# Reordered tensor-engine work in the layer-0 edge chunk, with filler matmuls added to keep the array busy

A Trainium2 kernel in raw Bass, reviewed for correctness before it was run.

## The reference

~~~python
import numpy as np
import jax
import jax.numpy as jnp
def _softmax(x, axis=-1):
    return jax.nn.softmax(x, axis=axis)
def _gelu(x):
    return jax.nn.gelu(x, approximate=True)
def _silu(x):
    return jax.nn.silu(x)
def _sigmoid(x):
    return jax.nn.sigmoid(x)
def _layernorm(x, axis=-1, eps=1e-05):
    m = jnp.mean(x, axis=axis, keepdims=True)
    v = jnp.var(x, axis=axis, keepdims=True)
    return (x - m) / jnp.sqrt(v + eps)
def _scatter_add(tgt, idx, src, axis=0):
    return tgt.at[idx].add(src)
def _segment_sum(src, seg, n):
    return jax.ops.segment_sum(src, seg, n)
kernel_name = 'mk_gnn_preln_d2_gnn_r8_87165e'
def setup_inputs(seed: int=0):
    np.random.seed(seed)
    _w = jnp.asarray
    def _rec_inputs():
        import jax
        import jax.numpy as jnp
        _gk = jax.random.key(seed)
        x = -0.0001006 + 1 * jax.random.normal(jax.random.fold_in(_gk, 1), (6250, 96), jnp.float32)
        src = jax.random.randint(jax.random.fold_in(_gk, 2), (200000,), 0, 6250, jnp.int32)
        dst = jnp.minimum((6250 * jax.random.uniform(jax.random.fold_in(_gk, 3), (200000,)) ** 2.0).astype(jnp.int32), 49999)
        _o = jnp.argsort(dst, stable=True)
        src = src[_o]
        dst = dst[_o]
        edge_attr_96 = 5.93493e-05 + 1.00006 * jax.random.normal(jax.random.fold_in(_gk, 12), (200000, 96), jnp.float32)
        return (x, src, dst, edge_attr_96)
    x, src, dst, edge_attr_96 = _rec_inputs()
    def _L0_gnn_setup():
        import jax, jax.numpy as jnp
        import numpy as np
        N_NODES = 6250
        N_EDGES = 100000
        NIN = 96
        NOUT = 96
        key = jax.random.key(seed)
        ks = jax.random.split(key, 10)
        s = 1.0 / np.sqrt(NIN)
        so = 1.0 / np.sqrt(NOUT)
        return {'x': jax.random.normal(ks[0], (N_NODES, NIN), dtype=jnp.float32), 'edge_index': jax.random.randint(ks[1], (2, N_EDGES), 0, N_NODES, dtype=jnp.int64), 'edge_attr': jax.random.normal(ks[2], (N_EDGES, NIN), dtype=jnp.float32), 'W_edge': jax.random.uniform(ks[3], (NIN, NIN), jnp.float32, -s, s), 'b_edge': jax.random.uniform(ks[4], (NIN,), jnp.float32, -s, s), 'eps': jnp.zeros((), dtype=jnp.float32), 'W1': jax.random.uniform(ks[5], (NOUT, NIN), jnp.float32, -s, s), 'b1': jax.random.uniform(ks[6], (NOUT,), jnp.float32, -s, s), 'W2': jax.random.uniform(ks[7], (NOUT, NOUT), jnp.float32, -so, so), 'b2': jax.random.uniform(ks[8], (NOUT,), jnp.float32, -so, so)}
    _L0_gnn_all = _L0_gnn_setup()
    _L0_gnn_in = {k: v for k, v in _L0_gnn_all.items() if k in ('W_edge', 'b_edge', 'eps', 'W1', 'b1', 'W2', 'b2')}
    del _L0_gnn_all
    def _L1_gnn_setup():
        import jax, jax.numpy as jnp
        import numpy as np
        EPS = 1e-07
        BETA = 1.0
        key = jax.random.key(seed)
        k1, k2, k3, k4 = jax.random.split(key, 4)
        N, E, D_IN, D_OUT = (6250, 100000, 96, 96)
        feat = jax.random.normal(k1, (N, D_IN), dtype=jnp.float32)
        src = jax.random.randint(k2, (E,), 0, N, dtype=jnp.int32)
        dst = jax.random.randint(k3, (E,), 0, N, dtype=jnp.int32)
        W = jax.random.normal(k4, (D_IN, D_OUT), dtype=jnp.float32) / np.sqrt(D_IN)
        b = jnp.zeros((D_OUT,), dtype=jnp.float32)
        return {'feat': feat, 'src': src, 'dst': dst, 'W': W, 'b': b}
    _L1_gnn_all = _L1_gnn_setup()
    _L1_gnn_in = {k: v for k, v in _L1_gnn_all.items() if k in ('W', 'b')}
    del _L1_gnn_all
    return {'x': x, 'src': src, 'dst': dst, 'edge_attr_96': edge_attr_96, 'L0_gnn_W_edge': _L0_gnn_in['W_edge'], 'L0_gnn_b_edge': _L0_gnn_in['b_edge'], 'L0_gnn_eps': _L0_gnn_in['eps'], 'L0_gnn_W1': _L0_gnn_in['W1'], 'L0_gnn_b1': _L0_gnn_in['b1'], 'L0_gnn_W2': _L0_gnn_in['W2'], 'L0_gnn_b2': _L0_gnn_in['b2'], 'L1_gnn_W': _L1_gnn_in['W'], 'L1_gnn_b': _L1_gnn_in['b']}
def reference(x, src, dst, edge_attr_96, L0_gnn_W_edge, L0_gnn_b_edge, L0_gnn_eps, L0_gnn_W1, L0_gnn_b1, L0_gnn_W2, L0_gnn_b2, L1_gnn_W, L1_gnn_b):
    import jax
    import jax.numpy as jnp
    def _L0_gnn_ref(x, edge_index, edge_attr, W_edge, b_edge, eps, W1, b1, W2, b2):
        import jax, jax.numpy as jnp
        import numpy as np
        N_NODES = 6250
        N_EDGES = 100000
        NIN = 96
        NOUT = 96
        ea = edge_attr @ W_edge.T + b_edge
        src, dst = (edge_index[0], edge_index[1])
        msg = jax.nn.relu(x[src] + ea)
        aggr = jax.ops.segment_sum(msg, dst, num_segments=N_NODES)
        h = (1.0 + eps) * x + aggr
        h = jax.nn.relu(h @ W1.T + b1)
        return h @ W2.T + b2
    def _L1_gnn_ref(feat, src, dst, W, b):
        import jax, jax.numpy as jnp
        import numpy as np
        EPS = 1e-07
        BETA = 1.0
        N = feat.shape[0]
        m = jax.nn.relu(feat[src]) + EPS
        logits = BETA * m
        seg_max = jax.ops.segment_max(logits, dst, num_segments=N)
        ex = jnp.exp(logits - seg_max[dst])
        denom = jax.ops.segment_sum(ex, dst, num_segments=N)
        a = ex / denom[dst]
        msg = jax.ops.segment_sum(a * m, dst, num_segments=N)
        feats = feat + msg
        return feats @ W + b
    edge_index = jnp.stack([src, dst])
    h = jnp.maximum(_layernorm(x, axis=-1), 0.0)
    x = x + _L0_gnn_ref(h, edge_index, edge_attr_96, L0_gnn_W_edge, L0_gnn_b_edge, L0_gnn_eps, L0_gnn_W1, L0_gnn_b1, L0_gnn_W2, L0_gnn_b2)
    h = jnp.maximum(_layernorm(x, axis=-1), 0.0)
    x = x + _L1_gnn_ref(h, src, dst, L1_gnn_W, L1_gnn_b)
    return x
_drawn_inputs = setup_inputs
def setup_inputs(seed=0):
    import zlib
    import numpy as np
    out = dict(_drawn_inputs(seed))
    spreads = {'L1_gnn_b': (0.0, 0.434)}
    factors = {'L0_gnn_b1': 8.0, 'L0_gnn_b2': 4.791}
    for name, (base, spread) in spreads.items():
        noise = np.random.default_rng([zlib.crc32(name.encode()), seed]).standard_normal(out[name].shape)
        drawn = base * np.exp(spread * noise) if base else spread * noise
        out[name] = jnp.asarray(drawn.astype(out[name].dtype))
    for name, factor in factors.items():
        out[name] = (out[name] * factor).astype(out[name].dtype)
    return out
~~~

## The kernel before

This version passed the check below.

Parts that the change does not touch are left out, as marked.

~~~python
from contextlib import ExitStack
import math
import numpy as np
import concourse.bass as bass
from concourse import mybir
F32 = mybir.dt.float32
F16 = mybir.dt.float16
I16 = mybir.dt.int16
I32 = mybir.dt.int32
ALU = mybir.AluOpType
ACT = mybir.ActivationFunctionType
AX = mybir.AxisListType
P = 128
N = 6250
E = 200000
D = 96
NP = 125
NJ = N // NP
LN_EPS = 1e-5
MSG_EPS = 1e-7
T = 8
CE = T * P
T_END = -(-E // P) % T
NS = 4
RS = 8
IS = 16
NC = -(-E // (CE * NS)) * NS
HC = NC // 2
WIN = 128
WIN_LOG2 = 7
WN = 8
WC = WN * NJ
NB = -(-N // P)
BW = P // WN
BU = 6
FEAT = 5760
DB = 36
GB = NB - DB
FETCH = [20, 20, 20, 19, 19, 19, 19, 19, 18, 18, 18, 18, 15]
FETCH_AT = [sum(FETCH[:g]) for g in range(GB + 1)]
LEAD = 6
ORDER = []
# ... lines 43 to 46 left out
EPAD = P * max(FETCH)
NE = 4
HIGH_ON_ACT = (2, 4)
NW2 = 2
NWIN = NB * BW
NPAD = NB * P - 1
NW = NPAD + 1 + WIN
MAXWIN = NW // WIN + 1
NT = NC * T
QT = -(-NT // P)
SC = 12
NSTEP = NC * SC
assert NSTEP > NT + NWIN - 1
GS = 3
GC = SC // GS
CB = 4
PW = 2
NPAIR = NWIN // PW
PB = CB // PW
OB = 4
SB = 392
assert NPAIR == SB and NPAIR % OB == 0
KEPT = DB * BW // PW
assert KEPT % OB == 0
MW = 20
assert MW >= SC + GC + 2
MS = 5
LO_SCALE = 2048.0
P_SCALE = 0.25
COUNT_MAX = 2048.0
JG = 5
NG = NJ // JG
UC = 250
UP = UC // NJ
HB = 4
TH = T // 2
NU = 5
UN = NJ // NU
AU = 7
EVEN = NP // 16 * 16
def gnn_kernel(nc, x, src, dst, tile_src, tile_dst, edge_t, edge_ends, w_edge_t, b_edge, eps,
               w1_t, b1, w2_t, b2, wg, bg, out):
    table0 = nc.dram_tensor("table0", (N, D), F32, kind="Internal").ap()
    table1 = nc.dram_tensor("table1", (N, 2 * D), F32, kind="Internal").ap()
    residual = nc.dram_tensor("residual", (N, D), F32, kind="Internal").ap()
    counts = nc.dram_tensor("counts", (P, NWIN, WC), F16, kind="Internal").ap()
    with ExitStack() as ctx:
        def sb(name, shape, dt=F32):
            return ctx.enter_context(nc.sbuf_tensor(name, shape, dt))
        def sem(name):
            return ctx.enter_context(nc.semaphore(name))
# ... lines 98 to 103 left out
        rows_buf = sb("rows_buf", [P, BW * WC])
        onehot = sb("onehot", [P, 2, T, WIN])
        onehot_x = sb("onehot_x", [P, T, WIN])
        index = sb("index", [P, IS, T], I32)
        dstf = sb("dstf", [P, NC * T])
        first_bc = sb("first_bc", [P, NC])
        rel_x = sb("rel_x", [P, T])
        win_step = sb("win_step", [P, MAXWIN])
        iota_w = sb("iota_w", [P, WIN])
        iota_c = sb("iota_c", [P, WC], I16)
        ident = sb("ident", [P, P])
        upper = sb("upper", [P, P])
        ones = sb("ones", [P, P])
        ones16 = sb("ones16", [P, P], F16)
        zeros = sb("zeros", [P, WC])
# ... lines 119 to 123 left out
        span = sb("span", [P, 2, NC])
        ends = sb("ends", [HC, 2, 2])
        dspan = sb("dspan", [HC, 2])
        ispan = sb("ispan", [HC, 2], I32)
# ... lines 128 to 184 left out
        step_tile = zone[:, NS * CE:NS * CE + NSTEP]
        flat_hot = onehot[:, :, :, :].rearrange("p a b c -> p (a b c)")
        iota_s = flat_hot[:, 0:NSTEP // 2].bitcast(I16)
        neg_win = flat_hot[:, NSTEP // 2:NSTEP // 2 + SB]
# ... lines 189 to 196 left out
        HJ = NJ // 2
# ... lines 198 to 204 left out
        fetch_hot = [buf.bitcast(F16)[:, 0:max(FETCH) * P].rearrange("p (k n) -> p k n", n=P)
                     for buf in (onehot[:, :, :, :].rearrange("p a b c -> p (a b c)"), dstf[:, :])]
        blocks = [buf.bitcast(F16) for buf in (planes[:, NJ * 2 * D:NJ * 2 * D + BW * WC // 2],
                                               rows_buf[:, 0:BW * WC // 2], rows_buf[:, BW * WC // 2:])]
        ps = ctx.enter_context(nc.psum_tensor("ps", [P, 8, 512], F32))
        ea_ps = ps[:, 0:2, 0:TH * D]
        sum_ps = [ps[0:D, 2 + k, 0:2 * WIN] for k in range(2)]
        count_ps = ps[:, 4:4 + CB, :].rearrange("p b c -> p (b c)")
        iota_ps = [ps[:, 2 + k, 2 * WIN:3 * WIN] for k in range(2)]
        x_in = [sem(f"x_in{u}") for u in range(NU)]
        filled = sem("filled")
# ... lines 216 to 270 left out
        onehot_done = sem("onehot_done")
        sum_done = sem("sum_done")
        acc_done = sem("acc_done")
        layer_summed = sem("layer_summed")
# ... lines 275 to 455 left out
        def _(pool):
            nc.gpsimd.iota(iota_d[:, :], pattern=[[1, P]], base=0, channel_multiplier=-1).then_inc(iota_ready, 1)
            nc.gpsimd.iota(iota_i[:, :], pattern=[[1, P]], base=0, channel_multiplier=0).then_inc(iota_ready, 1)
            nc.gpsimd.iota(iota_ti[:, :], pattern=[[P, QT]], base=0, channel_multiplier=1).then_inc(iota_ready, 1)
            nc.gpsimd.iota(step_i[:, :], pattern=[[WIN, MAXWIN]], base=WIN,
                           channel_multiplier=0).then_inc(iota_ready, 1)
            nc.gpsimd.memset(ones[:, :], 1.0).then_inc(filled, 1)
            nc.gpsimd.memset(ones16[:, :], 1.0).then_inc(filled, 1)
            nc.gpsimd.iota(iota_s, pattern=[[1, NSTEP]], base=0, channel_multiplier=0,
                           allow_small_or_imprecise_dtypes=True).then_inc(iota_ready, 1)
            nc.gpsimd.iota(iota_c[:, :], pattern=[[1, WC]], base=0, channel_multiplier=0,
                           allow_small_or_imprecise_dtypes=True).then_inc(iota_ready, 1)
            nc.gpsimd.memset(zeros[:, :], 0.0).then_inc(filled, 1)
            pool.wait_ge(filled, 3)
# ... lines 470 to 491 left out
            with pool.If(fast_of(pool) < 1):
# ... lines 493 to 495 left out
                with pool.Fori(0, NC // NS) as i:
                    for u in range(NS):
                        pool.wait_ge(sum_done, i * NS + (u + NC + 2))
                        pool.wait_ge(x_index[u // 2], (i + 1) * 16)
                        pool.sem_inc(gathers_begun, 1)
# ... lines 501 to 507 left out
                        pool.wait_ge(block_ps, 2 + ORDER.index(DB + g - 2) + 1)
                    gather(fetched[g % 2], weighted, fetch_ends[:, 0, FETCH_AT[g]:FETCH_AT[g + 1]], fetched_in[g % 2], FETCH[g])
            pool.end_ifs()
        @block.tensor
        def _(pe):
            pe.sem_inc(sum_done, NS)
            pe.sem_inc(step_done, SC)
            pe.sem_inc(mask_used, MS)
            pe.sem_inc(block_ps, 2)
            def transposes(layer):
                for g in range(NG):
                    pe.wait_ge(features, layer * NU + g * JG // UN + 1)
                    if layer == 0 and (g + 1) * JG % UN == 0:
                        pe.wait_ge(more_features, g * JG // UN + 1)
                    if g >= 2:
                        pe.wait_ge(turned_out, layer * NG + g - 1)
                    for k in range(JG):
                        last = nc.tensor.transpose(
                            ps[0:D, 2 * (g % 2) + k // 4, (k % 4) * P:(k % 4) * P + NP],
                            hs[:, g * JG + k, :], ident[0:NP, 0:NP])
                    last.then_inc(turned, 1)
            def sums(layer, u, into, hot, tiles=range(T)):
                values = (msg[:, u % 2], rows_x[:, u])[layer]
                for part in range(layer + 1):
                    for t in tiles:
                        last = nc.tensor.matmul(into[:, part * WIN:(part + 1) * WIN],
                                                values[:, t, part * D:(part + 1) * D],
                                                hot[:, t, :], start=(t == 0), stop=(t == T - 1))
                return last
            def more_sums(layer, u, more_of, before_of):
                with pe.If(more_of > 0):
                    with pe.Fori(0, more_of) as k:
                        pe.wait_ge(x_onehot[layer], before_of + k + 1)
                        sums(layer, u, sum_ps[u % 2], onehot_x[:, :, :]).then_inc(x_sum[layer], 1)
            def edge_linear(u, half):
                for t in range(half * TH, (half + 1) * TH):
                    last = nc.tensor.matmul(ea_ps[:, half, (t % TH) * D:(t % TH + 1) * D],
                                            edges[:, u, t * P:(t + 1) * P], wet[:, :], start=True, stop=True)
                return last
            def count_checks(g):
                if g == 0:
                    pe.wait_ge(bad_ready, 3)
                    nc.tensor.transpose(ps[0:1, 6, 0:P], bad[:, 2:3], ident[:, :])
                    nc.tensor.matmul(ps[0:1, 6, P:P + NB], ones[:, 0:1], in_block[:, :], start=True, stop=True)
                    nc.tensor.matmul(ps[0:NB, 7, 0:1], in_block[:, :], ones[:, 0:1], start=True, stop=True).then_inc(bad_ps, 1)
                if g == 3:
                    pe.wait_ge(edges_moved, 1)
                    nc.tensor.matmul(ps[0:1, 5, 0:NB], block_edges[:, :], upper[0:NB, 0:NB], start=True, stop=True
                                     ).then_inc(starts_ps, 1)
            def node_layer(ready, n_ready, inputs, weight, layer):
                pe.wait_ge(ready, n_ready)
                for g in range(NG):
                    if g >= 4:
                        pe.wait_ge(node_out, layer * NG + g - 3)
                    for k in range(JG):
                        last = nc.tensor.matmul(ps[0:NP, g % 4, k * D:(k + 1) * D],
                                                inputs[:, g * JG + k, :], weight[:, :],
                                                start=True, stop=True)
                    last.then_inc(node_ps, 1)
                    if layer == 0:
                        count_checks(g)
            pe.wait_ge(const_ready, 1)
            pe.wait_ge(filled, 4)
            pe.wait_ge(span_ready, 1)
            for q in range(2):
                for half in range(2):
                    last = nc.tensor.transpose(ps[0:HC, 6, (2 * q + half) * P:(2 * q + half + 1) * P],
                                               span[:, q, half * HC:(half + 1) * HC], ident[:, :])
            last.then_inc(span_turned, 1)
            transposes(0)
            pe.wait_ge(windows_ready, 1)
            for half in range(2):
                nc.tensor.matmul(ps[0:1, 7, half * HC:(half + 1) * HC], ends[:, 0, half:half + 1],
                                 ident[0:HC, 0:HC], start=True, stop=True)
                nc.tensor.matmul(ps[0:1, 7, NC + half * HC:NC + (half + 1) * HC], more[:, half:half + 1],
                                 ident[0:HC, 0:HC], start=True, stop=True)
            nc.tensor.matmul(ps[0:1, 5, 0:HC], more[:, 0:1], upper[0:HC, 0:HC], start=True, stop=True)
            nc.tensor.matmul(ps[0:1, 5, HC:NC], more[:, 0:1], ones[0:HC, 0:HC], start=True, stop=False)
            nc.tensor.matmul(ps[0:1, 5, HC:NC], more[:, 1:2], upper[0:HC, 0:HC], start=False, stop=True)
            nc.tensor.matmul(ps[:, 4, 0:NC], ones[0:HC, :], diag[:, :, :].rearrange("p a b -> p (a b)"),
                             start=True, stop=True).then_inc(meta_ps, 1)
            pe.wait_ge(most_ready, 1)
            nc.tensor.matmul(ps[:, 6, P:P + QT], after, tstat[:, 1, :], start=True, stop=True)
            nc.tensor.matmul(ps[:, 6, 2 * P:2 * P + QT], corner, tstat[:, 1, :], start=True, stop=True
                             ).then_inc(before_ps, 1)
            pe.wait_ge(bad_ready, 1)
            nc.tensor.matmul(ps[:, 6, 0:1], ones[:, :], bad[:, 0:1], start=True, stop=True).then_inc(bad_ps, 1)
            pe.wait_ge(turned_out, NG)
            pe.wait_ge(tail_out, 5)
            done = 0
            for b in range(NSTEP // SB):
                groups = tile_groups(b)
                for q in groups:
                    done += 1
                    pe.wait_ge(mask_ready, done)
                    last = nc.tensor.matmul(ps[:, b, 0:SB], ones16[:, :], masks[:, (done - 1) % MS, :],
                                            start=(q == groups[0]), stop=(q == groups[-1]))
                    last.then_inc(mask_used, 1)
                pe.wait_ge(mask_used, MS + done)
                pe.sem_inc(tile_ps, 1)
            for q in range(QT):
                done += 1
                pe.wait_ge(mask_ready, done)
                last = nc.tensor.matmul(ps[:, 6, 0:NPAIR], ones16[:, :], masks[:, (done - 1) % MS, :],
                                        start=(q == 0), stop=(q == QT - 1))
                last.then_inc(mask_used, 1)
            pe.wait_ge(mask_used, MS + done)
            pe.sem_inc(ready_ps, 1)
            for b in range(NSTEP // SB):
                groups = tile_groups(b)
                pe.wait_ge(part_out, b + 1)
                pe.wait_ge(part_cast, 3)
                if b >= 2:
                    pe.wait_ge(row_out, b - 1)
                for q in groups:
                    done += 1
                    pe.wait_ge(mask_ready, done)
                    for k in range(3):
                        last = nc.tensor.matmul(ps[:, 3 * (b % 2) + k, 0:SB], parts[:, k, q, :],
                                                masks[:, (done - 1) % MS, :],
                                                start=(q == groups[0]), stop=(q == groups[-1]))
                    last.then_inc(mask_used, 1)
                pe.wait_ge(mask_used, MS + done)
                pe.sem_inc(part_ps, 1)
            pe.wait_ge(w_in, 16 * 9)
            pe.wait_ge(part_out, 2 + NSTEP // SB)
            pe.wait_ge(row_out, NSTEP // SB)
            for k in range(CB):
                last = nc.tensor.matmul(ps[:, 4 + k, 0:WC], ones16[:, :], zeros[:, 0:WC // 2].bitcast(F16),
                                        start=True, stop=False, skip_group_check=True)
            last.then_inc(first_clear, 1)
            pe.wait_ge(edges_in[0], 16)
            pe.wait_ge(filled, 5)
            edge_linear(0, 0)
            edge_linear(0, 1).then_inc(ea_done, 1)
            pe.wait_ge(meta_ready, 1)
            def count_steps(c, u, g, banks, free):
                pe.wait_ge(pair_done, c * GC + (g + 1))
                pe.wait_ge(cleared, free)
                for k in range(GS):
                    nc.tensor.matmul(count_ps[:, bass.ds(banks[k], WC)], row_hot[:, u % 2, g * GS + k, :],
                                     pair_hot[:, g * GS + k, :], start=False, stop=False,
                                     skip_group_check=True).then_inc(step_done, 1)
            def steps_of(c):
                values = load(pe, flat_meta, c * MW, SC + GC + 2,
                              [(CB - 1) * 512] * SC + [NPAIR] * GC + [MAXWIN, NC * MAXWIN])
                free = [at_least_zero(pe, values[SC + g], NPAIR) for g in range(GC)]
                more_of, before_of = values[SC + GC:]
                return ([(values[g * GS:(g + 1) * GS], free[g]) for g in range(GC)],
                        [more_of, at_least_zero(pe, before_of, NC * MAXWIN)])
            def chunk(i, u, ends=False):
                c = i * NS + u
                v = (u + 1) % NS
                steps, more_at = steps_of(c)
                pe.wait_ge(row_done, c + 1)
                count_steps(c, u, 0, *steps[0])
                pe.wait_ge(msg_done, c + 1)
                pe.wait_ge(edges_in[v // 2], (i + (1 if v else 2)) * 16)
                edge_linear(v, 0)
                count_steps(c, u, 1, *steps[1])
                edge_linear(v, 1).then_inc(ea_done, 1)
                pe.wait_ge(onehot_done, c + 1)
                pe.wait_ge(acc_done, c + 1)
                sums(0, u, sum_ps[u % 2], onehot[:, u % 2], range(0, TH))
                count_steps(c, u, 2, *steps[2])
                sums(0, u, sum_ps[u % 2], onehot[:, u % 2], range(TH, T)).then_inc(sum_done, 1)
                if ends:
                    more_sums(0, u, *more_at)
                    last_sums(c + 1, u + 1)
                count_steps(c, u, 3, *steps[3])
                if not ends:
                    more_sums(0, u, *more_at)
            def last_sums(c, u):
                pe.wait_ge(msg_done, c + 1)
                pe.wait_ge(onehot_done, c + 1)
                pe.wait_ge(acc_done, c + 1)
                for t in range(T_END):
                    last = nc.tensor.matmul(sum_ps[u % 2][:, 0:WIN], msg[:, u % 2, t, :], onehot[:, u % 2, t, :],
                                            start=(t == 0), stop=(t == T_END - 1))
                last.then_inc(sum_done, 1)
                more_of, before_of = load(pe, flat_tail, (c + 1) * 3, 2, [MAXWIN, NC * MAXWIN])
                more_sums(0, u, more_of, at_least_zero(pe, before_of, NC * MAXWIN))
            with pe.Fori(0, NC // NS - 1) as i:
                for u in range(NS):
                    chunk(i, u)
            for u in range(NS - 1):
                chunk(NC // NS - 1, u, u == NS - 2)
            last_steps, _ = steps_of(NC - 1)
            pe.wait_ge(row_done, NC)
            pe.wait_ge(layer_summed, 1)
            for k in range(N // UC):
                if k >= HB:
                    pe.wait_ge(hidden_out, k - HB + 1)
                nc.tensor.matmul(ps[0:D, k % HB, 0:UC], w1s[:, :], acc[:, 0, k * UC:(k + 1) * UC],
                                 start=True, stop=True).then_inc(hidden_ps, 1)
                if k % HB == HB - 1 and k // HB < GC:
                    count_steps(NC - 1, NS - 1, k // HB, *last_steps[k // HB])
            node_layer(hidden_out, N // UC, uT.rearrange("f (j p) -> f j p", j=NJ), w2s, 0)
            with pe.If(fast_of(pe) > 0):
                pe.wait_ge(node_out, NG)
                def block_sums(s, b):
                    pe.wait_ge(block_in[b % 3], (b // 3 + 1) * 16)
                    pe.wait_ge(soft_done, s + 1)
                    for j in range(NJ):
                        last = nc.tensor.matmul(
                            ps[:, s % 2, 0:4 * D], blocks[b % 3][0:NP].rearrange("p (d j) -> p j d", j=NJ)[:, j, :],
                            table16[0:NP, j, :], start=(j == 0), stop=(j == NJ - 1))
                    last.then_inc(block_ps, 1)
                def fetched_sums(s, g):
                    pe.wait_ge(fetched_in[g % 2], fetched_before(g + 2))
                    pe.wait_ge(fetch_hot_done, g + 1)
                    pe.wait_ge(soft_done, s + 1)
                    for k in range(FETCH[g]):
                        last = nc.tensor.matmul(ps[:, s % 2, 0:4 * D], fetch_hot[g % 2][:, k, :],
                                                fetched[g % 2][:, k, :], start=(k == 0), stop=(k == FETCH[g] - 1))
                    last.then_inc(block_ps, 1)
                def turn(b, u):
                    pe.wait_ge(soft_done, b + 3)
                    pe.wait_ge(soft_added, b + 1)
                    nc.tensor.transpose(ps[0:D, 2 + u % 2, 0:P], soft[:, u % 2, 3, 0:D], ident[:, :]
                                        ).then_inc(soft_turned, 1)
                def finish(b, u):
                    pe.wait_ge(soft_added, b + 3)
                    pe.wait_ge(final_ready, b + 1)
                    nc.tensor.matmul(ps[:, 4 + u % 2, 0:D], node_t[0:D + 1, u % 2, :], wgs[:, :],
                                     start=True, stop=True).then_inc(final_ps, 1)
                for b in range(2):
                    pe.wait_ge(block_in[b], 16)
                for u in range(NU):
                    wait_high(pe, u)
                    pe.wait_ge(exp_low, u + 1)
                    pe.wait_ge(weighted_high, u + 1)
                    pe.wait_ge(parts_ready, u + 1)
                    for b in range(2):
                        for j in range(u * UN, (u + 1) * UN):
                            last = nc.tensor.matmul(
                                ps[:, b, 0:4 * D], blocks[b][0:NP].rearrange("p (d j) -> p j d", j=NJ)[:, j, :],
                                table16[0:NP, j, :], start=(j == 0), stop=(j == NJ - 1))
                        if u == NU - 1:
                            last.then_inc(block_ps, 1)
                turn(0, 0)
                for s in range(2, NB):
                    if ORDER[s] < DB:
                        block_sums(s, ORDER[s])
                    else:
                        fetched_sums(s, ORDER[s] - DB)
                    turn(s - 1, s - 1)
                    finish(s - 2, s - 2)
                turn(NB - 1, NB - 1)
                finish(NB - 2, NB - 2)
                finish(NB - 1, NB - 1)
            with pe.Else():
                pe.wait_ge(node_out, NG)
                transposes(1)
                with pe.Fori(0, NC // NS) as i:
                    for u in range(NS):
                        c = i * NS + u
                        more_of, before_of = load(pe, flat_tail, c * 3 + 3, 2, [MAXWIN, NC * MAXWIN])
                        before_of = at_least_zero(pe, before_of, NC * MAXWIN)
                        pe.wait_ge(x_rows[u], (i + 1) * (16 * T))
                        pe.wait_ge(onehot_done, c + (1 + NC))
                        pe.wait_ge(acc_done, c + (1 + NC))
                        sums(1, u, sum_ps[u % 2], onehot[:, u % 2]).then_inc(sum_done, 1)
                        more_sums(1, u, more_of, before_of)
                pe.wait_ge(ones_ready, 1)
                node_layer(update_ready, 1, by_column(h1t[:, 0:N]), wgs, 1)
            pe.end_ifs()
        @block.scalar
        def _(act):
            act.sem_inc(cleared, PB)
            for u in range(OB):
                act.sem_inc(stored[u], 16)
            def deviation_of(layer, u):
                act.wait_ge(variance, layer * NU + u + 1)
                nc.scalar.activation(deviations[:, units[u]], mean_var[:, units[u], 1], ACT.Sqrt,
                                     bias=ln_eps[0:NP, 0:1]).then_inc(deviation, 1)
            def feature(layer, u):
                act.wait_ge(scaled, layer * NU + u + 1)
                for j in range(u * UN, u * UN + (AU, UN)[layer]):
                    last = nc.scalar.activation(hs[:, j, :], xs[:, j, :], ACT.Relu, scale=inverse[:, j:j + 1],
                                                bias=shift[:, j:j + 1])
                last.then_inc(features, 1)
            def norm(layer, store):
                deviation_of(layer, 0)
                for u in range(1, NU):
                    deviation_of(layer, u)
                    feature(layer, u - 1)
                    store(u - 1)
                feature(layer, NU - 1)
                store(NU - 1)
            def table_store(u):
                act.wait_ge(features, u + 1)
                act.wait_ge(more_features, u + 1)
                for part in (slice(0, EVEN), slice(EVEN, NP)):
                    act.dma_start(table0.rearrange("(p j) d -> p j d", j=NJ)[part, units[u], :],
                                  hs[part, units[u], :]).then_inc(table_out, 16)
            def load_index(c, half):
                u = half * (NS // 2)
                act.dma_start(index[:, u:u + NS // 2, :].rearrange("p s t -> p (s t)"),
                              src[:, bass.ds(c * T, T * NS // 2)]).then_inc(x_index[half], 16)
            act.wait_ge(eps_ready, 1)
            nc.scalar.activation(ln_eps[:, 1:2], ln_eps[:, 0:1], ACT.Sqrt)
            norm(0, table_store)
            act.wait_ge(w_in, 16 * 9)
            nc.scalar.activation(epsp[:, :], epsc[:, :], ACT.Copy, bias=1.0).then_inc(epsp_ready, 1)
            act.wait_ge(epsp_ready, 1)
            for g in range(NG):
                act.wait_ge(turned, g + 1)
                for into, group in turned_group(acc[:, 0, 0:N], g):
                    last = nc.scalar.activation(into, group, ACT.Copy, scale=epsp[:, 0:1])
                last.then_inc(turned_out, 1)
            act.wait_ge(meta_ps, 1)
            for what, bank, lo in ((0, 7, NC), (1, 5, 0), (2, 7, 0)):
                nc.scalar.activation(tail[:, 1:NC + 1, what], ps[0:1, bank, lo:lo + NC], ACT.Copy).then_inc(tail_out, 1)
                if what < 2:
                    nc.scalar.activation(meta[:, :, SC + GC + what], ps[0:1, bank, lo:lo + NC], ACT.Copy
                                         ).then_inc(tail_out, 1)
            for k, (part, buf) in enumerate(((2, by_tile(t_row, F32)), (0, by_tile(t_dst, I32)),
                                             (1, by_tile(t_src, I32)))):
                act.wait_ge(part_ready, k + 1)
                nc.scalar.activation(parts[:, part], buf, ACT.Copy).then_inc(part_cast, 1)
            for b in range(NSTEP // SB):
# ... lines 830 to 848 left out
            with act.Fori(0, KEPT // OB) as i:
                needed = load(act, ready, i * OB, OB, [SC + NSTEP] * OB)
                for k in range(OB):
                    close(i * OB + k, k, needed[k], True)
            for k in range(OB):
                act.wait_ge(stored[k], (KEPT // OB + 1) * 16)
# ... lines 855 to 920 left out
            with act.Else():
# ... lines 922 to 928 left out
                with act.Fori(0, NC // NS) as i:
                    for u in range(1, NS, 2):
                        act.wait_ge(sum_done, i * NS + (u + 1 + NS + NC))
                        load_index(i * NS + (u + NS - 1), u // 2)
                for half in range(2):
# ... lines 934 to 936 left out
        def _(dve):
            def chained(signal):
                steps = [0]
                def chain(ins):
                    steps[0] += 1
                    ins.then_inc(signal, 1)
                    dve.wait_ge(signal, steps[0])
                return chain
            chain = chained(vchain)
# ... lines 946 to 969 left out
            def add_window(layer, sums_of, first):
                window = acc[:, 0:layer + 1, bass.ds(first, WIN)]
                return nc.vector.tensor_tensor(
                    window, window, sums_of[:, 0:(layer + 1) * WIN].rearrange("f (a w) -> f a w", w=WIN), ALU.add)
            def take_sums(layer, u, c, values):
                n, before, first = values
                before = at_least_zero(dve, before, NC * MAXWIN)
                dve.wait_ge(sum_done, c + (1 + NS + layer * NC))
                dve.wait_ge(acc_done, c + (2 + layer * NC))
                add_window(layer, sum_ps[u % 2], first).then_inc(acc_done, 1)
                with dve.If(n > 0):
                    with dve.Fori(0, n) as k:
# ... lines 982 to 988 left out
                        at = nc.s_assert_within(
                            first + (k + 1) * WIN, 0, NPAD,
                            skip_runtime_bounds_check_because="it is at most the chunk's last node")
                        add_window(layer, sum_ps[u % 2], at).then_inc(x_acc[layer], 1)
                        dve.wait_ge(x_acc[layer], before + k + 1)
            def add_node(layer, g):
# ... lines 995 to 1011 left out
            dve.wait_ge(iota_ready, 4)
            nc.vector.tensor_scalar(ident[:, :], iota_d[:, :], 0.0, None, ALU.is_equal)
            nc.vector.tensor_scalar(upper[:, :], iota_d[:, :], 0.0, None, ALU.is_gt)
            nc.vector.tensor_scalar(after, iota_d[:, :], 1.0, None, ALU.is_equal)
            nc.vector.tensor_scalar(corner, iota_d[:, :], float(1 - P), None, ALU.is_equal)
            nc.vector.tensor_copy(iota_w[:, :], iota_i[:, 0:WIN])
            nc.vector.tensor_copy(iota_t[:, :], iota_ti[:, :])
            nc.vector.tensor_copy(win_step[:, :], step_i[:, :]).then_inc(const_ready, 1)
# ... lines 1020 to 1037 left out
            turned_span = ps[0:HC, 6, :].rearrange("c (q h p) -> c q h p", q=2, h=2)
            nc.vector.tensor_reduce(ends[:, 0, :], turned_span[:, 0], AX.X, ALU.min)
            chain(nc.vector.tensor_reduce(ends[:, 1, :], turned_span[:, 1], AX.X, ALU.max))
            chain(nc.vector.tensor_tensor(dspan[:, :], ends[:, 1, :], ends[:, 0, :], ALU.subtract))
            chain(nc.vector.tensor_copy(ispan[:, :], dspan[:, :]))
            chain(nc.vector.tensor_scalar(more_i[:, :], ispan[:, :], WIN_LOG2, None, ALU.logical_shift_right))
            nc.vector.tensor_copy(more[:, :], more_i[:, :])
            for half in range(2):
                last = nc.vector.tensor_scalar(diag[:, half, :], ident[0:HC, 0:HC], ends[:, 0, half:half + 1], None,
                                               ALU.mult)
            last.then_inc(windows_ready, 1)
# ... lines 1049 to 1138 left out
            def add_rows(i, u):
                dve.wait_ge(ea_done, i * IS + (u + 1))
                into = rows[:, u % RS].rearrange("p (a b) d -> p a b d", b=TH)
                rounds = i * (IS // RS) + (1 + u // RS)
                dve.wait_ge(rows_in[u % RS], rounds * (16 * T))
# ... lines 1144 to 1151 left out
            def take_max(i, u):
                dve.wait_ge(add_done, i * IS + (u + RS + 1))
                dve.wait_ge(sum_done, i * IS + (u + 3))
                nc.vector.tensor_scalar(msg[:, u % 2].rearrange("p (a b) d -> p a b d", b=TH), by_bank,
                                        0.0, None, ALU.max).then_inc(msg_done, 1)
            def edge_hots(i, u):
                dve.wait_ge(sum_done, i * IS + (u + 3))
                hot(onehot[:, u % 2], T, dstf[:, bass.ds(i * (IS * T) + u * T, T)], iota_ps[u % 2]
                    ).then_inc(onehot_done, 1)
            def row_hots(i, u):
# ... lines 1162 to 1181 left out
            def next_rows(i, u):
                add_rows(i, u + 1)
                take_max(i, u + 1)
            def half_turn(i, u0, skip, ends=False):
                values = load(dve, flat_tail, i * (3 * IS) + u0 * 3 + 3 * skip, 3 * (NS - skip), limits * (NS - skip))
                values = [None] * skip + [values[3 * k:3 * k + 3] for k in range(NS - skip)]
                for u in range(NS - 1):
                    period(i, u0 + u, values[u])
                    if not ends or u + 2 < NS:
                        next_rows(i, u0 + u)
                u = NS - 1
                if not ends:
                    period(i, u0 + u, values[u])
                    next_rows(i, u0 + u)
# ... lines 1196 to 1359 left out
            with dve.Else():
# ... lines 1361 to 1375 left out
                with dve.Fori(0, NC // NS) as i:
                    for u in range(NS):
                        c = i * NS + u
                        values = load(dve, flat_tail, c * 3 + 3, 3, limits)
                        dve.wait_ge(sum_done, c + (3 + NC))
                        hot(onehot[:, u % 2], T, dstf[:, bass.ds(c * T, T)]).then_inc(onehot_done, 1)
                        if u:
                            take_sums(1, u - 1, c - 1, last_values)
# ... lines 1384 to 1395 left out
_ORDER = ("x", "src", "dst", "tile_src", "tile_dst", "edge_t", "edge_ends", "w_edge_t", "b_edge", "eps",
          "w1_t", "b1", "w2_t", "b2", "wg", "bg")
def kernel(x, src, dst, edge_attr_96, L0_gnn_W_edge, L0_gnn_b_edge, L0_gnn_eps, L0_gnn_W1, L0_gnn_b1,
# ... lines 1399 to 1410 left out
    dst_tiles = tiles(dst, QT * P, NPAD)
    ends = np.zeros((2, E + EPAD), np.int32)
    ends[1] = NPAD
    ends[0, :E] = np.asarray(src)
    ends[1, :E] = np.asarray(dst)
    arrays = {
        "x": np.asarray(x),
# ... lines 1418 to 1421 left out
        "edge_t": edge_t,
        "edge_ends": ends,
        "w_edge_t": np.ascontiguousarray(np.asarray(L0_gnn_W_edge).T),
        "b_edge": np.asarray(L0_gnn_b_edge).reshape(1, D),
# ... lines 1426 to 1434 left out
    args = [nc.dram_tensor(k, arrays[k].shape, mybir.dt.from_np(arrays[k].dtype), kind="ExternalInput").ap()
            for k in _ORDER]
    out = nc.dram_tensor("out", (N, D), F32, kind="ExternalOutput").ap()
# ... lines 1438 to 1441 left out
~~~

## The change

The change regroups what the tensor engine does in each edge chunk of layer 0. The edge linear of the next chunk starts first, all four groups of count steps run before the segment sums, and the eight sum matmuls form one uninterrupted run. Short runs of dummy fp32 matmuls (`keep_busy`) fill the stretches where the engine would wait, so that its clock gate stays open. Their results go to spare columns of PSUM that nobody reads.

~~~diff
--- before.py
+++ after.py
@@ -654,30 +654,32 @@
                 free = [at_least_zero(pe, values[SC + g], NPAIR) for g in range(GC)]
                 more_of, before_of = values[SC + GC:]
                 return ([(values[g * GS:(g + 1) * GS], free[g]) for g in range(GC)],
                         [more_of, at_least_zero(pe, before_of, NC * MAXWIN)])
+            def keep_busy(u, n):
+                for k in range(n):
+                    nc.tensor.matmul(ps[:, 2 + u % 2, 3 * WIN:4 * WIN], ones[:, :], ident[:, :], start=True, stop=True)
             def chunk(i, u, ends=False):
                 c = i * NS + u
                 v = (u + 1) % NS
                 steps, more_at = steps_of(c)
                 pe.wait_ge(row_done, c + 1)
-                count_steps(c, u, 0, *steps[0])
                 pe.wait_ge(msg_done, c + 1)
                 pe.wait_ge(edges_in[v // 2], (i + (1 if v else 2)) * 16)
                 edge_linear(v, 0)
+                count_steps(c, u, 0, *steps[0])
+                keep_busy(u, 6)
                 count_steps(c, u, 1, *steps[1])
                 edge_linear(v, 1).then_inc(ea_done, 1)
+                count_steps(c, u, 2, *steps[2])
+                count_steps(c, u, 3, *steps[3])
                 pe.wait_ge(onehot_done, c + 1)
                 pe.wait_ge(acc_done, c + 1)
-                sums(0, u, sum_ps[u % 2], onehot[:, u % 2], range(0, TH))
-                count_steps(c, u, 2, *steps[2])
-                sums(0, u, sum_ps[u % 2], onehot[:, u % 2], range(TH, T)).then_inc(sum_done, 1)
+                sums(0, u, sum_ps[u % 2], onehot[:, u % 2]).then_inc(sum_done, 1)
+                more_sums(0, u, *more_at)
+                keep_busy(u, 6)
                 if ends:
-                    more_sums(0, u, *more_at)
                     last_sums(c + 1, u + 1)
-                count_steps(c, u, 3, *steps[3])
-                if not ends:
-                    more_sums(0, u, *more_at)
             def last_sums(c, u):
                 pe.wait_ge(msg_done, c + 1)
                 pe.wait_ge(onehot_done, c + 1)
                 pe.wait_ge(acc_done, c + 1)
~~~

## The check

The check is the build for the chip, then a run in the instruction-level simulator with its race detector on. The run must end, and the outputs must be finite and agree with the reference within bounds. The ways it can end:

A. it passes
B. a data race: two accesses to the same memory (SBUF, PSUM or DRAM) that nothing orders, a PSUM bank conflict among them
C. a semaphore race: a wait that different increments can meet, or an increment or clear that is not ordered with a wait and can change what the wait sees
D. deadlock or hang: instructions wait on each other for ever, whether the build finds the cycle, the simulator stops, or the run times out
E. NaN or inf turns up in an output or on the way
F. wrong values: finite, but they differ from the reference by more than the check allows
G. a read of memory that was never written or still holds another tile's data, or an access out of bounds
H. the build refuses the kernel: no space, an operand or instruction that the hardware rules do not allow, or a check of the builder such as low-precision accumulation
I. the chip stops the program with an error

## The review, before the run

**PSUM banks 2 and 3 (least trusted).** `keep_busy` writes `ps[:, 2 + u % 2, 3 * WIN:4 * WIN]`, columns 384–511 on all 128 partitions. The same bank holds `sum_ps[u % 2]` (columns 0–255, partitions 0–95) and `iota_ps[u % 2]` (columns 256–383). The bytes are disjoint, but the bank and the quadrants are shared. The Trainium skill's page "PSUM — Partial Sum Buffer" says a TensorE write and a VectorE read in one bank and quadrant collide even at different columns. The order must therefore hold per bank.

The old code kept that order. PE touched bank `2 + u % 2` only after `pe.wait_ge(onehot_done, c + 1)` and `pe.wait_ge(acc_done, c + 1)`. After `sum_done`, only `more_sums` wrote it, handshaking with Vector through `x_onehot` and `x_sum`. One copy of the iota per bank fits the same discipline.

*Second `keep_busy(u, 6)`, after the sums.*
- `sum_done` starts at NS = 4, so chunk c's `.then_inc(sum_done, 1)` brings it to c + 5.
- `take_sums` for chunk c waits `c + (1 + NS)` = c + 5, then `add_window` reads `sum_ps[u % 2]`.
- `edge_hots` for chunk c + 2 waits (c + 2) + 3 = c + 5, then reads `iota_ps` of the same parity.
- Both reads are released by the increment that precedes the six fillers.
- The fillers wait on nothing and signal nothing. With `more_of` equal to 0, `more_sums` adds no order either.
- PE next waits on `acc_done` for this bank in chunk c + 2, long after the fillers were issued.

*First `keep_busy(u, 6)`, after group 0.* PE has seen `row_done`, `msg_done`, `edges_in`, `pair_done` and `cleared`. The `onehot_done` and `acc_done` waits come later. `edge_hots` for this chunk may still be reading `iota_ps[u % 2]`. The body of `period` is not shown, so an earlier Vector signal might cover this read by program order. The second site has no such cover.

NC is 196, so `chunk` runs 195 times with 12 fillers each. Six fp32 matmuls right after `sum_done` also make a real overlap in time likely.

**Accumulation bits.** `start=True` in a filler clears bits across the bank. The eight layer-0 sum matmuls are now contiguous, and each `more_sums` group is whole. No open group loses its partial sum, and sum and iota data stay. Count groups are in banks 4–7. Safe.

**Count steps moved ahead of the sums.** Groups keep the order 0, 1, 2, 3, so `step_done` counts and the `cleared` thresholds stay valid. A deadlock would need pair group 2 or 3 of chunk c to wait for chunk c's sums. The visible Vector waits for that period reach back no further than chunk c − 1: the tail offset gives `period` chunk c − 1's values, and `edge_hots` and `take_max` for c + 1 need c − 1. `add_rows` for c + 1 needs `ea_done` = c + 2, raised before groups 2 and 3. Safe as far as shown.

**End of the layer.** In chunk NC − 2, group 3 now precedes `last_sums`. Vector's ending is partly hidden, so a small hang risk remains. `last_sums` for chunk 195 uses the other bank and its own waits.

**`ea_ps` banks 0 and 1.** `edge_linear(v, 0)` still follows `msg_done` at c + 1, so the previous contents have been consumed. `edges_in` waits are unchanged. Safe.

**`more_sums`.** It now precedes the fillers and still pairs one `x_onehot` wait with one `x_sum` increment. Counts are unchanged.

**Operands and numerics.** `ones` and `ident` are fp32 128×128 constants, covered by the `filled` and `const_ready` waits. The output is 128 fp32 columns inside one bank. Nobody reads it, and no data sum changes order. Safe.

The likely first failure is an unordered PE write and Vector access in bank 2 or 3.

A 13%, B 79%, C 1%, D 3%, E 1%, F 1%, G 0.5%, H 0.5%, I 1%.

Forecast: B.

## The result

The version failed with a data race.

~~~text
PsumBankConflict: PSUM bank conflict (core 0): DVE READ(ps) and the earlier PE WRITE(ps) both use PSUM bank 2, partitions 0-31, and nothing orders them: the earlier instruction is PE instruction #298 and engine DVE is only synchronized with PE instructions through #292. Two engines may not access one 2048-byte PSUM bank within the same 32-partition quadrant at the same time, reads included and whether or not their bytes overlap (here partitions 0-127 on PE and 0-127 on DVE): the bank is one single-ported RAM per partition and the hardware does not arbitrate. On trn2 the NEFF runs to completion and NRT reports TRAINIUM_NC_ERROR_TYPE_PSUM_COLLISION (NRT_EXEC_COMPLETED_WITH_ERR, code 1004), a colliding read can return corrupted data and a colliding Activation or DVE write is mostly dropped; measured for every pairing of a PE write, an Activation read or write and a DVE read or write in one block, clean across quadrants and across banks. Order the two with a semaphore wait, or put them on different banks. (neuron-cc's scheduler fences such pairs, in a pass concourse does not run; Tile serializes the accesses to each PSUM bank.)
Prior Instruction I-2521 :  PE Matmult out=[dt.float32@ps_set+1408:[[4096, 128], [1, 128]]] in=[dt.float32@ident_set:[[128, 128], [1, 128]], dt.float32@ones_set:[[128, 128], [1, 128]]] start_tensor_calc=True stop_tensor_calc=True tile_size=(128, 128) tile_position=(0, 0) 
Current Instruction I-8299 : DVE TensorTensor wait:S[sum_done]>=5 out=[dt.float32@onehot_set:[[2048, 128], [1, 1024]]] in=[dt.float32@ps_set+1280:[[4096, 128], [0, 8], [1, 128]], dt.float32@dstf_set+16:[[1568, 128], [1, 8], [0, 128]]] op=AluOpType.is_equal  update:S[onehot_done]++1
~~~

## The repair

A later version passed the same check. Against the failing version:

~~~diff
--- before.py
+++ after.py
@@ -657,32 +657,32 @@
                         [more_of, at_least_zero(pe, before_of, NC * MAXWIN)])
             def keep_busy(u, n):
                 for k in range(n):
                     nc.tensor.matmul(ps[:, 2 + u % 2, 3 * WIN:4 * WIN], ones[:, :], ident[:, :], start=True, stop=True)
             def chunk(i, u, ends=False):
                 c = i * NS + u
                 v = (u + 1) % NS
                 steps, more_at = steps_of(c)
                 pe.wait_ge(row_done, c + 1)
+                pe.wait_ge(onehot_done, c + 1)
+                pe.wait_ge(acc_done, c + 1)
                 pe.wait_ge(msg_done, c + 1)
                 pe.wait_ge(edges_in[v // 2], (i + (1 if v else 2)) * 16)
                 edge_linear(v, 0)
                 count_steps(c, u, 0, *steps[0])
                 keep_busy(u, 6)
                 count_steps(c, u, 1, *steps[1])
                 edge_linear(v, 1).then_inc(ea_done, 1)
                 count_steps(c, u, 2, *steps[2])
                 count_steps(c, u, 3, *steps[3])
-                pe.wait_ge(onehot_done, c + 1)
-                pe.wait_ge(acc_done, c + 1)
+                keep_busy(u, 6)
                 sums(0, u, sum_ps[u % 2], onehot[:, u % 2]).then_inc(sum_done, 1)
                 more_sums(0, u, *more_at)
-                keep_busy(u, 6)
                 if ends:
                     last_sums(c + 1, u + 1)
             def last_sums(c, u):
                 pe.wait_ge(msg_done, c + 1)
                 pe.wait_ge(onehot_done, c + 1)
                 pe.wait_ge(acc_done, c + 1)
                 for t in range(T_END):
                     last = nc.tensor.matmul(sum_ps[u % 2][:, 0:WIN], msg[:, u % 2, t, :], onehot[:, u % 2, t, :],
                                             start=(t == 0), stop=(t == T_END - 1))
~~~

## Which parts matter

Each of these was run through the same check:

- only the part of the repair at lines 666 to 666 (from `pe.wait_ge(msg_done, c + 1)`) of the failing version: failed with a data race, as before
- only the part of the repair at lines 675 to 679 (from `pe.wait_ge(onehot_done, c + 1)`) of the failing version: passed the check

## Why

**The fault.** In `chunk`, the failing version ends a chunk's work in this order:

- `sums(0, u, sum_ps[u % 2], onehot[:, u % 2]).then_inc(sum_done, 1)`
- `more_sums(0, u, *more_at)`
- `keep_busy(u, 6)`

The fillers write columns 384–511 of bank `2 + u % 2`. That bank also holds `sum_ps[u % 2]` and `iota_ps[u % 2]`. The increment that hands the bank to Vector therefore comes before the last PE writes into it. The fillers signal nothing, and a Vector wait for that increment does not cover them.

**The message.** Each partition of `ps` has 4096 columns in banks of 512.

- `ps_set+1408` is 1024 + 384, which is bank 2, column 384. That is the `keep_busy` output for even `u`.
- `ps_set+1280` is 1024 + 256, which is `iota_ps[0]`.
- The Vector instruction reads `dstf_set+16` and waits for `sum_done` at 5. In `edge_hots` the offset is `i * (IS * T) + u * T` = 128i + 8u, and the wait is `i * IS + (u + 3)`. Both give i = 0, u = 2, so this is the one-hot for chunk 2.
- `pe.sem_inc(sum_done, NS)` presets the semaphore to 4. Chunk 0's sums raise it to 5.

Vector is thus ordered after chunk 0's last sum matmul and after nothing later. The numbers fit this. If that matmul is #292 and no extra windows run, the six fillers are #293 to #298, and the tool names #298. The bytes are disjoint, but the bank and quadrants are the same, and that is the conflict.

**The repair.** The runs of its parts decide.

- Lines 675 to 679 alone passed. That part moves the second `keep_busy(u, 6)` ahead of `sums`, so the `sum_done` increment now comes after all twelve fillers of the chunk in PE program order. A Vector wait on `sum_done` then covers them. This is a cure: the release now comes after the chunk's last filler. `more_sums` still writes the bank later, under its own `x_onehot` and `x_sum` handshake.
- Line 666 alone failed as before. It adds earlier waits on `onehot_done` and `acc_done`, which order PE behind earlier Vector work. They cannot order Vector behind trailing fillers.

The part that passed also deletes the two waits at lines 675 and 676 without replacing them. It still leaves the first `keep_busy`, the new filler site and the sums ordered. Some other wait on PE's path must cover the `onehot_done` and `acc_done` conditions in this check. The candidates are `row_done`, `msg_done`, `edges_in`, `pair_done` and `cleared`.

The visible code makes `msg_done` plausible. `next_rows` runs `take_max` for the next chunk after `period` of the current one, so that signal follows all of that `period` on Vector. The body of `period` is left out, so this is not settled. The early waits of the full repair state the order openly and do not depend on this cover, but they are not what removed the failure.

**Not involved.** The earlier `edge_linear`, the regrouped count steps, the contiguous sums and the first filler site all remain in the version that passed. Moving only the trailing fillers and keeping the two waits at their old lines was not run.

**Not settled.** `take_sums` for chunk 0 also waits for `sum_done` at 5 and reads the same bank, so the same fillers trail the increment it waits for. Whether another wait inside `period` orders that pair is not shown. Why `edge_hots` was reported first depends on the hidden order inside `period` and on timing.

## On a chip

It could do harm on a chip. The Trainium skill's page "PSUM — Partial Sum Buffer" reports that a TensorE write overlapping a VectorE read in one bank and quadrant raises `PSUM_COLLISION` (status 1004), even at different columns, and that colliding reads mostly return wrong data. When no extra windows run, six matmuls follow soon after the releasing increment, so an overlap in time is likely, but no chip run of this kernel is shown.

## The review in hindsight

The forecast and the cause were right. The deciding step was "Both reads are released by the increment that precedes the six fillers." It came from working out `sum_done` as c + 5 for both `take_sums` of chunk c and `edge_hots` of chunk c + 2, and from judging conflict by bank instead of by column. The tool reported that second pair, with c = 0.

The review also raised the first `keep_busy` site and noted that "an earlier Vector signal might cover this read by program order". The part run that passed left that site in place, even without the `onehot_done` and `acc_done` waits, so some cover did exist in this check. With the body of `period` left out, leaving that question open and ranking the second site higher was the sound reading.

The reordered count steps, the end of the layer and the accumulation bits were judged safe or low risk, and the repaired version keeps all of them.

## What to carry to other kernels

When filler or dummy matmuls are added, treat their PSUM output as a real access to the whole bank, even if nobody reads those columns. List every other tenant of the bank, and find the increment that releases it to another engine. Check each write to that bank that follows the increment in the producer's program order: it needs its own ordering against the reader, as `more_sums` has through `x_onehot` and `x_sum`. An extra wait placed before the increment does not order the reader behind a write that trails it. Here the part run that moved the fillers in front of the signalling matmul passed the check. A write moved earlier must still come after the bank's previous readers are done, so check that side as well.
